# A change to a kernel

A Trainium2 kernel in raw Bass. Each change is traced through the code before it is run; then its result is given, and at the end why.

## The inputs

From the reference program:

~~~python
kernel_name = 'mk_seq_postln_d1_jaxref_r8_00a292'
~~~

The reference program's inputs, by name, type and shape:

~~~text
L0_attn_x: float32 [8, 512, 128]
L0_attn_W_in: float32 [128, 288]
L0_attn_w_conv: float32 [4, 1, 288]
L0_attn_b_conv: float32 [288]
L0_attn_theta: float32 [1, 1, 32, 4, 4]
L0_attn_decay_slopes: float32 [28]
L0_attn_anchor_slopes: float32 [4]
L0_attn_score_scale: float32 [32]
L0_attn_deriv_logits: float32 [3]
L0_attn_norm_scale: float32 [32]
L0_attn_W_re: float32 [16, 4]
L0_attn_W_im: float32 [16, 4]
L0_attn_W_out: float32 [128, 128]
L0_ffn_Wqkv: float32 [6, 128, 3072]
L0_ffn_q_scale: float32 [6, 64]
L0_ffn_k_scale: float32 [6, 64]
L0_ffn_Wo: float32 [6, 1024, 128]
L0_ffn_ln_g: float32 [6, 128]
L0_ffn_ln_b: float32 [6, 128]
L0_ffn_W1: float32 [6, 128, 682]
L0_ffn_b1: float32 [6, 682]
L0_ffn_W2: float32 [6, 341, 128]
L0_ffn_b2: float32 [6, 128]
~~~

## The kernel

This version passes the check below. Parts that the changes do not touch are left out, as marked.

~~~python
from contextlib import ExitStack
import numpy as np
import concourse.bass as bass
from concourse import mybir
F32 = mybir.dt.float32
BF16 = mybir.dt.bfloat16
F32R = mybir.dt.float32r
I32 = mybir.dt.int32
ALU = mybir.AluOpType
ACT = mybir.ActivationFunctionType
AX = mybir.AxisListType
P = 128
B, L, D = 8, 512, 128
TILES = L // P
K, H, M = 32, 4, 4
TAPS = 4
# ... lines 17 to 21 left out
DEPTH, HEADS, DH, WIN = 6, 16, 64, 32
DEPTH_RUN = DEPTH
INNER = HEADS * DH
PAIRS = HEADS // 2
HID = int(D * 4 * 2 / 3)
CHUNKS = [(c, min(P, HID - c)) for c in range(0, HID, P)]
PAD = WIN + 1
# ... lines 29 to 31 left out
def constants():
    f = np.float32
    ident = np.eye(P, dtype=f)
# ... lines 35 to 63 left out
        self.sem, self.names, self.at = sem, names, 0
# ... lines 65 to 76 left out
    def __init__(self, sem, per=1):
        self.sem, self.per = sem, per
# ... lines 79 to 88 left out
    for _ in range(3):
# ... lines 90 to 95 left out
def state_space_layer(nc, a, XT, X1T, ident):
    ORDER = [c + 4 * i for c in range(4) for i in range(2)]
    with ExitStack() as ctx:
        def sb(name, shape, dt=F32):
            return ctx.enter_context(nc.sbuf_tensor("a_" + name, shape, dt))
        def sem(name):
            return ctx.enter_context(nc.semaphore("a_" + name))
        bank = [ctx.enter_context(nc.psum_tensor(f"a_bank{i}", [P, 512], F32)) for i in range(8)]
        xin, xtok = sb("xin", [P, B, L]), sb("xtok", [P, B, TILES, D])
        w_in, w_out = sb("w_in", [P, TOTAL]), sb("w_out", [P, D])
        taps, bias = sb("taps", [P, 3, TAPS]), sb("bias", [P, 3])
        theta, logit = sb("theta", [P, P, M]), sb("logit", [P, 3])
        top, weights, total = sb("top", [P, 1]), sb("weights", [P, 3]), sb("total", [P, 1])
# ... lines 109 to 158 left out
        PROJ, VALUES, SPREAD, OUT = {2: 0, 0: 1, 1: 0}, 1, 2, 3
        CUM, MAPPED, SQUARES = [4, 5], 6, 7
# ... lines 161 to 172 left out
        def ways(engine, own, r, feat, sums, norm):
# ... lines 174 to 178 left out
            def before(steps, name, need=True):
# ... lines 180 to 203 left out
        def _(sp):
# ... lines 205 to 210 left out
        def _(dve):
# ... lines 212 to 239 left out
            dve.tensor_scalar(time_w[:, :], time_w[:, :], soft[:, 8:9], None, ALU.mult).then_inc(vector_ready, 1)
            dve.tensor_scalar(w16[:, 0:4], w16[:, 0:4], nscale[:, 0:1], None, ALU.mult)
            dve.tensor_scalar(w16[:, 4:8], w16[:, 4:8], nscale[:, 1:2], None, ALU.mult).then_inc(vector_ready, 1)
# ... lines 243 to 252 left out
            def body(r, feat, sums, norm):
                after, before, do = ways(dve, dve_s, r, feat, sums, norm)
# ... lines 255 to 341 left out
        def _(act):
# ... lines 343 to 346 left out
            act.activation(soft[:, 1:2], soft[:, 0:1], ACT.Exp, scale=-1.0).then_inc(scalar_ready, 1)
# ... lines 348 to 350 left out
            act.activation(time_w[:, :], time_w[:, :], ACT.Exp, scale=-1.0).then_inc(scalar_ready, 1)
            act.wait_ge(setup_done, 1)
            def body(r, feat, sums, norm):
                after, before, do = ways(act, act_s, r, feat, sums, norm)
# ... lines 355 to 366 left out
                def whole_turns(t):
# ... lines 368 to 370 left out
                    do(f"feat_whole{t}", lambda: act.activation(whole[:, t % 2, :], phase[:, t % 2, :], ACT.Identity, bias=magic[:, 0:1]))
                def sin_cos(t):
                    after(dve_s, f"feat_turn_abs{t}")
                    do(f"feat_sin{t}", lambda: act.activation(sin[:, t, :], turn[:, t % 2, :], ACT.Sin, scale=-TWO_PI))
                    do(f"feat_cos{t}", lambda: act.activation(cos[:, t, :], turn_abs[:, t % 2, :], ACT.Sin, scale=-TWO_PI, bias=quarter[:, 0:1]))
# ... lines 376 to 381 left out
                do("feat_values", lambda: act.activation(values[:, :, :].rearrange("p t c -> p (t c)"), bank[VALUES][:, :], ACT.Identity))
# ... lines 383 to 395 left out
                before(dve_s, f"feat_im{TILES - 1}", feat)
                do("feat_g", lambda: act.activation(g_tok[:, :, :].rearrange("p t c -> p (t c)"), bank[VALUES][:, :], ACT.Identity))
# ... lines 398 to 402 left out
                do("norm_stored", lambda: act.activation(slot(XT, r, 2)[:, PAD:], bank[OUT][:, :], ACT.Identity))
                do("norm_kept", lambda: act.activation(slot(X1T, r, 2), bank[OUT][:, :], ACT.Identity))
# ... lines 405 to 413 left out
        def _(pe):
# ... lines 415 to 420 left out
            def body(r, feat, sums, norm):
                after, before, do = ways(pe, pe_s, r, feat, sums, norm)
# ... lines 423 to 425 left out
                def cumulate(k):
# ... lines 427 to 429 left out
                    def products():
                        for t in range(TILES):
                            cols, rows = slice(P * t, P * t + P), slice(P * c, P * c + P)
                            mm = pe.matmul(bank[CUM[k % 2]][:, cols], moments[:, t, rows], late[:, 0:P], start=True, stop=(t == 0))
                            if t:
                                earlier = tiles_before[:, t - 2, rows] if t >= 2 else moments[:, 0, rows]
                                mm = pe.matmul(bank[CUM[k % 2]][:, cols], earlier, late[:, P:2 * P], start=False, stop=True)
                        return mm
# ... lines 438 to 446 left out
                def turn_tiles(name, to, source):
                    def products():
                        for t in range(TILES):
                            mm = pe.transpose(bank[to][:, P * t:P * t + P], source(t), ident[:, :])
                        return mm
                    do(name, products)
                def out_products():
                    for t in range(TILES):
                        mm = pe.matmul(bank[OUT][:, P * t:P * t + P], yg[:, P * t:P * t + P], w_out[:, :], start=True, stop=True)
                    return mm
                before(act_s, "feat_g", feat)
                before(act_s, "feat_z1", feat)
                project(0)
                project(2)
                before(act_s, "sum_num6", sums)
                before(dve_s, f"feat_im{TILES - 1}", sums)
                before(pool_s, "feat_before1", sums)
# ... lines 464 to 466 left out
                before(act_s, "sum_num7", sums)
                cumulate(1)
                before(dve_s, "sum_yg", sums)
# ... lines 470 to 477 left out
                before(act_s, "norm_kept", norm)
                do("norm_out", out_products)
                before(dve_s, "sum_ms", sums)
# ... lines 481 to 484 left out
                before(dve_s, "feat_den", feat)
# ... lines 486 to 503 left out
        def _(pool):
            pool.sem_inc(pool_s.sem, ONE)
            def body(r, feat, sums, norm):
                after, before, do = ways(pool, pool_s, r, feat, sums, norm)
# ... lines 508 to 512 left out
                def phases(t):
# ... lines 514 to 516 left out
                    else:
                        before(dve_s, f"feat_turn{t + 2}", feat)
                    do(f"feat_phase{t}", lambda: pool.tensor_tensor(
                        phase[:, t % 2, :].rearrange("p (c m) -> p c m", m=M), theta[:, :, :],
                        values[:, t, :].unsqueeze(2).to_broadcast([P, P, M]), ALU.mult))
# ... lines 522 to 534 left out
def attention_layers(nc, a, XT, ident):
    with ExitStack() as ctx:
        def sb(name, shape, dt=F32):
            return ctx.enter_context(nc.sbuf_tensor("b_" + name, shape, dt))
# ... lines 539 to 541 left out
        scores = ctx.enter_context(nc.psum_tensor("b_scores", [P, 2, 512], F32))
        turned = [ctx.enter_context(nc.psum_tensor(f"b_turned{i}", [P, 4, P], F32)) for i in range(2)]
        mix = ctx.enter_context(nc.psum_tensor("b_mix", [P, 2, 512], F32))
        wqk = sb("wqk", [P, 2 * INNER])
        w_hi, w_lo = sb("w_hi", [P, 2 * INNER], F32R), sb("w_lo", [P, 2 * INNER], F32R)
        wvT, wo = sb("wvT", [DH, HEADS, D]), sb("wo", [DH, HEADS, D])
        wvo = sb("wvo", [P, HEADS, D])
        w1_wide = 2 * HID + P - CHUNKS[-1][1]
        w1_hi, w1_lo = sb("w1_hi", [P, w1_wide], F32R), sb("w1_lo", [P, w1_wide], F32R)
        w2 = sb("w2", [P, len(CHUNKS), D])
        vectors, vec = sb("vectors", [P, DEPTH, 9]), sb("vec", [P, 9])
        B1, B1_GATE, LN_G, LN_B, B2 = 0, 3, 6, 7, 8
        rope, qk_scale = sb("rope", [P, TILES, 2, 2, DH]), sb("qk_scale", [P, 2, 2, DH])
        table = sb("table", [P, TILES, 2, 2, DH])
        mask = sb("mask", [P, 2, 512], BF16)
        ident16 = sb("ident16", [P, P], BF16)
        xs = sb("xs", [P, 2, WIN + P])
        doubled = sb("doubled", [P, 2, TILES, 2, 2 * WIN])
# ... lines 560 to 565 left out
        qT, kT = sb("qT", [P, PAIRS, P]), sb("kT", [P, 2, PAIRS, 2, WIN + P])
        top, total = sb("top", [P, HEADS]), sb("total", [P, HEADS])
        prob, probT = sb("prob", [P, HEADS, 2 * WIN]), sb("probT", [P, PAIRS, P])
        y = sb("y", [P, PAIRS, 2, P])
        xn_hi, xn_lo = sb("xn_hi", [P, L], F32R), sb("xn_lo", [P, L], F32R)
        hid = sb("hid", [P, 3, L])
        mask32 = hid[:, 0:2, :]
        xf, xn, xnT = hid[:, 0, :], hid[:, 1, :].rearrange("p (t d) -> p t d", d=D), hid[:, 2, :]
# ... lines 574 to 583 left out
        low_staged = event("low_staged")
        tokens_doubled = event("tokens_doubled")
        qk_projected = event("qk_projected", 4)
        squared = event("squared", 4)
        rotated = event("rotated", 4)
        squares_summed = event("squares_summed", 4)
        norm_step = event("norm_step", 4)
        logged, rooted = event("logged"), event("rooted")
        rope_summed, normed = event("rope_summed", 4), event("normed", 4)
# ... lines 593 to 595 left out
        top_found, subtracted = event("top_found", 2), event("subtracted", 2)
        exped = event("exped", 2)
        totalled, inverted, weighed = event("totalled", 2), event("inverted"), event("weighed", 2)
        p_turned, p_placed = event("p_turned", 2), event("p_placed", 2)
        keys_turned, keys_placed = event("keys_turned"), event("keys_placed")
        mixed, placed = event("mixed", 4), event("placed", 4)
        attn_projected, attn_added = event("attn_projected"), event("attn_added")
        f_staged, f_turned, f_copied = event("f_staged"), event("f_turned"), event("f_copied")
        f_norm_step, f_normed = event("f_norm_step", 4), event("f_normed")
        f_back, f_scaled = event("f_back"), event("f_scaled", 2)
# ... lines 606 to 609 left out
        f_out, f_added = event("f_out"), event("f_added")
        flat = lambda x: x[:, :, :].rearrange("p c t -> p (c t)")
        gate_in = [scores[:, 0, :], flat(turned[0]), scores[:, 0, :]]
        value_in = [scores[:, 1, :], flat(turned[1]), scores[:, 1, :]]
        def wait(engine, ev, rounds, part=None):
            engine.wait_ge(ev.sem, ev.value(rounds, part))
        def lags(t, prev, new):
            return new, (new or t < 1) and (prev or t >= 1), (new or t < 2) and (prev or t >= 2)
        def norm_columns(prev, t, cur, n, it):
            return slice(0 if cur else 32, 32 + TILES if prev and t == 3 else 32), n if cur else it * TILES
# ... lines 620 to 634 left out
        def at_slot(x, s):
            return XT[x, s, :] if isinstance(s, int) else XT[x, bass.ds(s, 1), :].rearrange("p o t -> p (o t)")
        b1 = a["b1"]
        fixed = [(rope[:, :, :, :, :].rearrange("p t q c d -> p (t q c d)"), a["rope"]),
                 (mask32[:, :, :].rearrange("p n c -> p (n c)"), a["mask"]),
                 (vectors[:, :, LN_G], a["ln_g"]), (vectors[:, :, LN_B], a["ln_b"]), (vectors[:, :, B2], a["b2"])]
        for c, (c0, rows) in enumerate(CHUNKS):
# ... lines 642 to 645 left out
        def _(sp):
# ... lines 647 to 650 left out
            with sp.Fori(0, DEPTH_RUN) as layer:
# ... lines 652 to 654 left out
                wait(sp, tables_made, layer - 1)
                sp.dma_start(qk_scale[:, :, :, :].rearrange("p q c d -> p (q c d)"),
                             one(a["qk_scale"]).rearrange("o p n -> p (o n)")).then_inc(scale_loaded.sem, 16)
                wait(sp, wvo_made, layer - 1)
                sp.dma_start(wvT[:, :, :], one(a["WvT"]).rearrange("o p h n -> p (o h) n")).then_inc(wvo_loaded.sem, 16)
                sp.dma_start(wo[:, :, :], one(a["Wo"]).rearrange("o (h p) n -> p (o h) n", p=DH)).then_inc(wvo_loaded.sem, 16)
                wait(sp, weights_split, layer)
                sp.dma_start(wqk[:, 0:2 * HID], one(a["W1"]).rearrange("o p n -> p (o n)")).then_inc(w1_loaded.sem, 16)
                wait(sp, f_out, layer * B - 1)
                sp.dma_start(w2[:, 0:2, :], a["W2"][bass.ds(layer, 1), 0:2 * P].rearrange("o (c p) n -> p (o c) n", p=P)).then_inc(w2_loaded.sem, 16)
# ... lines 665 to 671 stand in the diff
                dve.sem_inc(ev.sem, 2 * ev.per)
            for x in (w1_hi, w1_lo):
                dve.memset(x[:, 2 * HID:].bitcast(F32), 0.0)
            dve.memset(vectors[:, :, :], 0.0).then_inc(fixed_made.sem, 1)
            dve.memset(kT[:, 0, :, :, :].rearrange("p c n t -> p (c n t)"), 0.0)
            dve.memset(kT[:, 1, :, :, :].rearrange("p c n t -> p (c n t)"), 0.0).then_inc(fixed_made.sem, 1)
            dve.wait_ge(fixed_loaded.sem, 16 * len(fixed))
            dve.tensor_copy(ident16[:, :], ident[:, :])
            dve.tensor_copy(mask[:, :, :], mask32[:, :, :]).then_inc(fixed_made.sem, 1)
            def make_vec(layer):
                rd = layer * B - 1
                for ev in (hidden, f_scaled, gated):
                    wait(dve, ev, rd)
                src = vectors[:, layer, :] if isinstance(layer, int) else vectors[:, bass.ds(layer, 1), :].rearrange("p o c -> p (o c)")
                dve.tensor_copy(vec[:, :], src).then_inc(vec_made.sem, 1)
                wait(dve, vec_made, layer)
            def make_b2(layer):
                dve.tensor_copy(b2[:, :], vec[:, B2:B2 + 1]).then_inc(b2_made.sem, 1)
                wait(dve, b2_made, layer)
            def body(layer, it, s, before, older, first, new, ahead, following, second=False):
                prev = before is not None
                if first:
                    dve.wait_ge(qkv_loaded.sem, layer * 16 + 16)
                    wait(dve, qk_projected, it * TILES - 1)
                    for j in range(4):
                        cols = slice(512 * j, 512 * j + 512)
# ... lines 698 to 701 left out
                    wait(dve, rotated, it * TILES - 1)
                    for q in range(2):
                        for c in range(2):
                            tb = dve.tensor_tensor(table[:, :, q, c, :], rope[:, :, q, c, :],
                                                   qk_scale[:, q, c, :].unsqueeze(1).to_broadcast([P, TILES, DH]), ALU.mult)
                    tb.then_inc(tables_made.sem, 1)
                    wait(dve, tables_made, layer)
                    if not prev:
                        make_vec(layer)
                        make_b2(layer)
                for t in range(TILES):
                    cur, l1, l2 = lags(t, prev, new)
                    n = it * TILES + t
                    i = t % 2
                    def add_attention():
                        if (new or t < 3) and (prev or t >= 3):
                            wait(dve, attn_projected, n - 3)
                            at = PAD + P * ((t - 3) % TILES)
                            x = at_slot(slice(0, P), s if t >= 3 else before)[:, at:at + P]
                            dve.tensor_tensor(x, x, mix[:, 0, 0:P], ALU.add).then_inc(attn_added.sem, 1)
                    if cur:
                        wait(dve, qk_turned, n - 2)
                        for j in range(4):
                            kind = j // 2
                            wait(dve, squared, n, j)
                            heads = proj[j % 2][:, :].rearrange("p (h c d) -> p h c d", c=2, d=DH // 2)
                            cos = table[:, t, kind, 0, :].rearrange("p (c d) -> p c d", c=2).unsqueeze(1).to_broadcast([P, 8, 2, DH // 2])
                            sin = table[:, t, kind, 1, :].rearrange("p (c d) -> p c d", c=2).unsqueeze(1).to_broadcast([P, 8, 2, DH // 2])
                            dve.tensor_tensor(qk[:, i, j, :].rearrange("p (h c d) -> p h c d", c=2, d=DH // 2), heads, cos, ALU.mult)
                            wait(dve, rope_summed, n - 1, j)
                            dve.tensor_tensor(other[:, j, :].rearrange("p (h c d) -> p h c d", c=2, d=DH // 2),
                                              heads[:, :, ::-1, :], sin, ALU.mult).then_inc(rotated.sem, 1)
                            for k in (() , (0, 1), (), (2, 3))[j]:
                                dve.tensor_reduce(ss[:, 8 * k:8 * k + 8], sq[:, k, :].rearrange("p (h d) -> p h d", d=DH),
                                                  AX.X, ALU.add).then_inc(squares_summed.sem, 1)
                        wait(dve, squares_summed, n)
                    cols, round = norm_columns(prev, t, cur, n, it)
                    if prev and t == 3:
                        wait(dve, f_copied, it - 1)
                        for k in range(TILES):
                            st = dve.bn_stats(stats[:, k, :], xn[:, k, :])
# ... lines 743 to 751 left out
                    if cur or prev and t == 3:
                        x, y, h = ss[:, cols], inv[:, i, cols], half[:, cols]
                        dve.scalar_tensor_tensor(out=x, in0=x, scalar=1e-24, in1=x, op0=ALU.max, op1=ALU.max).then_inc(norm_step.sem, 1)
                    add_attention()
                    if older is not None and t == 0:
                        wait(dve, f_out, it - 2)
                        z = at_slot(slice(0, P), older)[:, PAD:]
                        dve.scalar_tensor_tensor(out=z, in0=mix[:, 1, :], scalar=b2[:, 0:1], in1=z,
# ... lines 760 to 763 left out
                    half_heads = lambda x, j: x[:, 8 * j:8 * j + 8]
                    wide = lambda x, j: half_heads(x, j).unsqueeze(2).to_broadcast([P, 8, 2 * WIN])
                    s3 = [scores[:, j, :].rearrange("p (h k) -> p h k", k=2 * WIN) for j in range(2)]
                    if l1:
                        for j in range(2):
                            wait(dve, scored, n - 1, j)
                            dve.tensor_reduce(half_heads(top, j), s3[j], AX.X, ALU.max).then_inc(top_found.sem, 1)
                    if cur or prev and t == 3:
                        wait(dve, rooted, round)
                        dve.scalar_tensor_tensor(out=h, in0=y, scalar=-0.5, in1=y, op0=ALU.mult, op1=ALU.mult).then_inc(norm_step.sem, 1)
                        wait(dve, norm_step, round, 1)
                        dve.tensor_tensor(h, h, x, ALU.mult).then_inc(norm_step.sem, 1)
                        wait(dve, norm_step, round, 2)
                        dve.scalar_tensor_tensor(out=y, in0=h, scalar=1.5, in1=y, op0=ALU.add, op1=ALU.mult).then_inc(norm_step.sem, 1)
                    if prev and t == 3:
                        wait(dve, norm_step, round, 3)
                        dve.scalar_tensor_tensor(out=shift[:, :], in0=mv[:, :, 0], scalar=-1.0, in1=inv[:, i, 32:],
                                                 op0=ALU.mult, op1=ALU.mult).then_inc(f_norm_step.sem, 1)
                    def hide(c):
                        rows = CHUNKS[c][1]
                        wait(dve, gated, it - 1, c)
                        wait(dve, f_value, it - 1, c)
                        dve.scalar_tensor_tensor(out=hid[0:rows, c, :], in0=value_in[c][0:rows], scalar=vec[0:rows, B1 + c:B1 + c + 1],
                                                 in1=hid[0:rows, c, :], op0=ALU.add, op1=ALU.mult).then_inc(hidden.sem, 1)
                    if l1:
                        for j in range(2):
                            wait(dve, top_found, n - 1, j)
                            wait(dve, p_turned, n - 2)
                            dve.tensor_tensor(half_heads(prob, j), s3[j], wide(top, j), ALU.subtract).then_inc(subtracted.sem, 1)
# ... lines 793 to 804 stand in the diff
                        for c in range(len(CHUNKS)):
                            hide(c)
                        if first:
                            make_vec(layer)
                    if first and t == 3:
                        dve.wait_ge(w1_loaded.sem, layer * 16 + 16)
                        dve.tensor_copy(w1_hi[:, 0:2 * HID], wqk[:, 0:2 * HID]).then_inc(w1_split.sem, 1)
                        wait(dve, w1_split, layer, 0)
                        dve.tensor_tensor(w1_lo[:, 0:2 * HID], wqk[:, 0:2 * HID], w1_hi[:, 0:2 * HID].bitcast(F32), ALU.subtract).then_inc(w1_split.sem, 1)
            rounds(dve, body)
        @blk.scalar
        def _(act):
            for ev in (staged, logged, rooted, squared, qk_placed, carried, exped, p_placed, keys_placed, placed, wvo_placed, f_staged, f_copied, f_normed, f_scaled, gated):
                act.sem_inc(ev.sem, 2 * ev.per)
            act.preload_act_table_set("natural_log_exp_and_others")
            wait(act, fixed_made, 0)
            def body(layer, it, s, before, older, first, new, ahead, following, second=False):
                prev = before is not None
                for t in range(TILES):
                    cur, l1, l2 = lags(t, prev, new)
                    n = it * TILES + t
                    i = t % 2
                    def stage(t, s):
                        n = it * TILES + t
                        wait(act, tokens_doubled, n - 2)
                        wait(act, low_staged, n - 2)
                        wait(act, qk_projected, n - 2)
                        for h in range(2):
                            ch = slice(DH * h, DH * h + DH)
                            at = PAD - WIN + P * (t % TILES) - h
                            cp = act.activation(xs[ch, t % 2, :], at_slot(ch, s)[:, at:at + WIN + P], ACT.Identity)
                        cp.then_inc(staged.sem, 1)
                        wait(act, staged, n, 0)
                        act.activation(x_hi[:, t % 2, :], xs[:, t % 2, WIN:], ACT.Identity).then_inc(staged.sem, 1)
                    def square(j, t):
                        n = it * TILES + t
                        wait(act, qk_projected, n, j)
                        wait(act, squares_summed, n - 1, j)
                        act.activation(sq[:, j, :], proj[j % 2][:, :], ACT.Square).then_inc(squared.sem, 1)
                    def place_qk(p):
                        o, j = (t - 1) % 2, TURNS[p]
                        wait(act, qk_turned, n - 1, p)
                        pairs = slice(4 * (j % 2), 4 * (j % 2) + 4)
                        if j < 2:
                            cp = act.activation(qT[:, pairs, :], turned[j % 2][:, :, :], ACT.Identity)
                        else:
                            for h in range(2):
                                ch = slice(DH * h, DH * h + DH)
                                cp = act.activation(kT[ch, o, pairs, h, WIN:], turned[j % 2][ch, :, :], ACT.Identity)
                        cp.then_inc(qk_placed.sem, 1)
                    def place(j):
# ... lines 856 to 859 left out
                        act.activation(y[:, :, h, WIN * w0:WIN * w0 + 2 * WIN].rearrange("p c (w q) -> p w c q", q=WIN),
                                       mix[:, h, :].rearrange("p (w c q) -> p w c q", w=2, q=WIN), ACT.Identity).then_inc(placed.sem, 1)
                    def open_gate(c):
                        rows = CHUNKS[c][1]
                        wait(act, f_gate, it - 1, c)
                        act.activation(hid[0:rows, c, :], gate_in[c][0:rows], ACT.Gelu,
                                       bias=vec[0:rows, B1_GATE + c:B1_GATE + c + 1]).then_inc(gated.sem, 1)
                    if cur and t == 0 and not ahead:
                        stage(0, s)
                        square(0, 0)
                        square(1, 0)
                    if l1:
                        place_qk(0)
                        place_qk(1)
                    if cur and t < TILES - 1:
                        stage(t + 1, s)
                    elif cur and following is not None:
                        stage(TILES, following)
# ... lines 878 to 883 stand in the diff
                    if l2:
# ... lines 885 to 897 stand in the diff
                        act.activation(log[:, cols], ss[:, cols], ACT.Ln).then_inc(logged.sem, 1)
                        wait(act, logged, round)
                        wait(act, normed, round - 2)
                        act.activation(inv[:, i, cols], log[:, cols], ACT.Exp, scale=-0.5).then_inc(rooted.sem, 1)
                    if l1:
                        o = (t - 1) % 2
                        wait(act, qk_placed, n - 1)
                        act.activation(kT[:, 1 - o, :, :, 0:WIN].rearrange("p c n t -> p (c n) t"),
                                       kT[:, o, :, :, P:].rearrange("p c n t -> p (c n) t"), ACT.Identity).then_inc(carried.sem, 1)
                    if prev and t == 3:
                        wait(act, f_norm_step, it - 1)
                        for k in range(TILES):
                            cp = act.activation(xn[:, k, :], xn[:, k, :], ACT.Identity, scale=inv[:, i, 32 + k:33 + k], bias=shift[:, k:k + 1])
                        cp.then_inc(f_normed.sem, 1)
# ... lines 912 to 941 stand in the diff
                            wait(act, wvo_made, layer, j)
                            act.activation(wvo[:, 4 * j:4 * j + 4, :], turned[j % 2][:, :, :], ACT.Identity).then_inc(wvo_placed.sem, 1)
# ... lines 944 to 950 stand in the diff
                    n, i = it * TILES + t, t % 2
# ... lines 952 to 962 stand in the diff
                        tokens = xs[:, i, WIN * w:WIN * w + 2 * WIN].unsqueeze(1).to_broadcast([P, 2, 2 * WIN])
                        cp = pool.tensor_copy(doubled[:, i, w, :, :], tokens)
                    cp.then_inc(tokens_doubled.sem, 1)
                    for j in range(4):
                        wait(pool, rotated, n, j)
                        pool.tensor_tensor(qk[:, i, j, :], qk[:, i, j, :], other[:, j, :], ALU.add).then_inc(rope_summed.sem, 1)
                        if j == 1 and (t < TILES - 1 or following is not None):
                            stage_low(t + 1)
                    wait(pool, norm_step, n)
                    for j in TURNS:
                        wait(pool, rope_summed, n, j)
# ... lines 974 to 979 stand in the diff
            for ev in (qk_projected, qk_turned, scored, p_turned, keys_turned, mixed, attn_projected, wvo_made,
                       f_turned, f_back, f_gate, f_value, f_out):
                pe.sem_inc(ev.sem, 2 * ev.per)
            wait(pe, fixed_made, 0)
            def body(layer, it, s, before, older, first, new, ahead, following, second=False):
                prev = before is not None
                for t in range(TILES):
                    cur, l1, l2 = lags(t, prev, new)
                    n = it * TILES + t
                    l3 = (new or t < 3) and (prev or t >= 3)
                    i = t % 2
                    def project(j, t):
                        n, i = it * TILES + t, t % 2
                        cols = slice(512 * j, 512 * j + 512)
                        if first and t == 0:
                            wait(pe, weights_split, layer, 2 * j + 1)
                        if j == 0:
                            wait(pe, low_staged, n)
                        if j >= 2:
                            wait(pe, rotated, n, j - 2)
                        elif j == 1:
                            wait(pe, rotated, n - 1, 3)
                        else:
                            wait(pe, rotated, n - 1, 2)
# ... lines 1004 to 1006 left out
                    def turn_qk(p):
                        j = TURNS[p]
                        wait(pe, normed, n - 1, p)
                        if p >= 2:
                            wait(pe, qk_placed, n - 1, p - 2)
                        elif p == 0:
                            wait(pe, keys_placed, n - 1)
                        elif l3:
                            wait(pe, p_placed, n - 3)
                        if p < 2 and prev and t == 0:
# ... lines 1017 to 1024 stand in the diff
                    def mix_windows(w0):
                        for w in (w0, w0 + 1):
                            for h in range(2):
                                half = slice(DH * h, DH * h + DH)
                                if w0 and w == w0:
                                    wait(pe, placed, n - 2, h)
                                mm = pe.matmul(mix[:, h, 256 * (w - w0):256 * (w - w0) + 256].rearrange("p (c q) -> p c q", q=WIN),
                                               keys[half, (t - 2) % TILES, w, :], probT[half, :, WIN * w:WIN * w + WIN],
                                               start=True, stop=True)
                                if w > w0:
                                    mm.then_inc(mixed.sem, 1)
                    def score(j):
# ... lines 1037 to 1039 left out
                        wait(pe, subtracted, n - 2, j)
                        if prev and t == 0:
# ... lines 1042 to 1044 left out
                        for c in range(4):
                            for w in range(TILES):
                                q = slice(WIN * w, WIN * w + WIN)
                                mm = pe.matmul(scores[q, j, P * c:P * c + P].rearrange("p (n k) -> p n k", n=2), qT[:, 4 * j + c, q],
                                               kT[:, (t - 1) % 2, 4 * j + c, :, WIN * w:WIN * w + 2 * WIN],
                                               start=False, stop=True, skip_group_check=True)
                        mm.then_inc(scored.sem, 1)
                    def map_heads(h, pairs=range(PAIRS)):
                        if first and t == 3:
                            wait(pe, wvo_placed, layer)
                        wait(pe, placed, n - 3, 2 + h)
                        for c in pairs:
                            mm = pe.matmul(mix[:, 0, 0:P], wvo[:, 2 * c + h, :], y[:, c, h, :],
                                           start=(h == 0 and c == 0), stop=(h == 1 and c == PAIRS - 1))
                        if h and c == PAIRS - 1:
                            mm.then_inc(attn_projected.sem, 1)
                    def feed():
                        wait(pe, w1_split, layer - 1 if first else layer)
                        wait(pe, f_scaled, it - 1, 0)
                        wait(pe, subtracted, n - 1 if l1 else it * TILES - 1)
                        for c, (c0, _) in enumerate(CHUNKS):
                            if c == 1:
                                wait(pe, f_scaled, it - 1)
                                wait(pe, keys_placed, n if new else it * TILES - 1)
# ... lines 1069 to 1071 left out
                            for out, at in ((gate_in[c], HID + c0), (value_in[c], c0)):
                                pe.matmul(out, w1_hi[:, at:at + P], xn_hi[:, :], start=True, stop=False)
                                pe.matmul(out, w1_lo[:, at:at + P], xn_hi[:, :], start=False, stop=False)
                            if c == 1:
                                wait(pe, f_low, it - 1)
                            for low in ((), (0, 1), (2,))[c]:
                                b0 = CHUNKS[low][0]
                                pe.matmul(gate_in[low], w1_hi[:, HID + b0:HID + b0 + P], xn_lo[:, :], start=False, stop=True).then_inc(f_gate.sem, 1)
                                pe.matmul(value_in[low], w1_hi[:, b0:b0 + P], xn_lo[:, :], start=False, stop=True).then_inc(f_value.sem, 1)
                    if cur and t == 0 and not ahead:
                        project(0, 0)
                        project(1, 0)
                    if l1:
                        turn_qk(0)
                        turn_qk(1)
                    if l3:
                        map_heads(0)
                    if older is not None and t == 0:
                        wait(pe, placed, n - 3 if l3 else (it - 1) * TILES - 1)
                        pe.wait_ge(w2_loaded.sem, (layer - 1 if first or second else layer) * 32 + 32)
                        for c, (c0, rows) in enumerate(CHUNKS):
# ... lines 1093 to 1098 stand in the diff
                    if l1:
                        turn_qk(2)
                        turn_qk(3)
                    if l3:
                        map_heads(1)
                    if l2:
                        for j in range(2):
                            wait(pe, weighed, n - 2, j)
                            wait(pe, qk_placed, n - 1 if l1 else n - 2, 2 + j)
                            for c in range(4):
                                pr = prob[:, 8 * j + 2 * c:8 * j + 2 * c + 2, :].rearrange("p h k -> p (h k)")
                                mm = pe.transpose(turned[j][:, c, :], pr, ident[:, :])
                            mm.then_inc(p_turned.sem, 1)
                    if l1:
                        score(0)
                        score(1)
                    if l2:
# ... lines 1116 to 1121 stand in the diff
                    if cur and (t < TILES - 1 or following is not None):
                        project(0, t + 1)
                        project(1, t + 1)
                    if cur:
                        wait(pe, tokens_doubled, n)
                        if l2:
                            wait(pe, p_placed, n - 2, 0)
                        elif l1:
                            wait(pe, qk_placed, n - 1, 2)
# ... lines 1131 to 1142 stand in the diff
                        for k in range(TILES):
                            mm = pe.transpose(turned[1][:, k, :], xn[:, k, :], ident[:, :])
                        mm.then_inc(f_back.sem, 1)
                    if l2:
                        mix_windows(2)
                    if prev and t == 3:
                        feed()
                    if first and t == 2:
                        pe.wait_ge(wvo_loaded.sem, layer * 32 + 32)
                        for j in range(4):
                            if j >= 2:
# ... lines 1154 to 1161 stand in the diff
                                mm = pe.matmul(turned[j % 2][:, c, :], wvT[:, 4 * j + c, :], wo[:, 4 * j + c, :], start=True, stop=True)
                            mm.then_inc(wvo_made.sem, 1)
            rounds(pe, body)
def final_norm(nc, a, XT, X1T, ident, out):
    with ExitStack() as ctx:
        def sb(name, shape, dt=F32):
            return ctx.enter_context(nc.sbuf_tensor("c_" + name, shape, dt))
        def sem(name):
            return ctx.enter_context(nc.semaphore("c_" + name))
        bank = [ctx.enter_context(nc.psum_tensor(f"c_bank{i}", [P, TILES, D], F32)) for i in range(2)]
        total, tok = sb("total", [P, 2, L]), sb("tok", [P, 2, TILES, D])
        stats, mv = sb("stats", [P, TILES, 6]), sb("mv", [P, TILES, 2])
        dev, eps, pause = sb("dev", [P, TILES]), sb("eps", [P, 1]), sb("pause", [P, 1])
        added, turned, deviation = sem("added"), sem("turned"), sem("deviation")
# ... lines 1176 to 1181 left out
        def _(dve):
            dve.sem_inc(steps.sem, ONE + len(steps.names))
            dve.memset(eps[:, :], LN_EPS)
            with dve.Fori(0, B // 2) as s2:
# ... lines 1186 to 1189 left out
                for q in range(2):
                    s = s2 * 2 + q
                    dve.wait_ge(turned, s + 3)
# ... lines 1193 to 1200 left out
                    for t in range(TILES):
                        step(dve.tensor_scalar(tok[:, q, t, :], bank[q][:, t, :], mv[:, t, 0:1], dev[:, t:t + 1],
                                               ALU.subtract, ALU.mult), f"norm{t}{q}", False)
        @blk.gpsimd
        def _(pool):
            pool.sem_inc(turned, 2)
            with pool.Fori(0, B // 2) as s2:
                for q in range(2):
                    s = s2 * 2 + q
                    pool.wait_ge(turned, s + 1)
                    pool.tensor_tensor(total[:, q, :], XT[:, bass.ds(s, 1), PAD:].rearrange("p o t -> p (o t)"),
                                       X1T[:, bass.ds(s, 1), :].rearrange("p o t -> p (o t)"), ALU.add).then_inc(added, 1)
        @blk.scalar
        def _(act):
            with act.Fori(0, B // 2) as s2:
                for q in range(2):
                    act.wait_ge(steps.sem, steps.count(s2 + 1, f"mean{TILES - 1}{q}"))
                    act.activation(dev[:, :], mv[:, :, 1], ACT.Sqrt, bias=eps[:, 0:1]).then_inc(deviation, 1)
        @blk.tensor
        def _(pe):
            with pe.Fori(0, B // 2) as s2:
                for q in range(2):
# ... lines 1223 to 1225 left out
                    for t in range(TILES):
                        mm = pe.transpose(bank[q][:, t, :], total[:, q, P * t:P * t + P], ident[:, :])
                    mm.then_inc(turned, 1)
        @blk.sync
        def _(sp):
# ... lines 1231 to 1239 left out
def build(nc, a, out, layers=True):
    with ExitStack() as ctx:
        XT = ctx.enter_context(nc.sbuf_tensor("XT", [P, B, SPAN], F32))
        X1T = ctx.enter_context(nc.sbuf_tensor("X1T", [P, B, L], F32))
        ident = ctx.enter_context(nc.sbuf_tensor("ident", [P, P], F32))
        state_space_layer(nc, a, XT, X1T, ident)
        if layers:
            attention_layers(nc, a, XT, ident)
        final_norm(nc, a, XT, X1T, ident, out)
def lay_out(x):
# ... lines 1250 to 1253 left out
    back = np.concatenate([qk[..., DH // 2:], qk[..., :DH // 2]], -1)
    qk = np.stack([qk, back], 2)
    W2 = g["L0_ffn_W2"]
    d = dict(
# ... lines 1258 to 1264 left out
        WvT=f(g["L0_ffn_Wqkv"][:, :, 2 * INNER:].reshape(DEPTH, D, HEADS, DH).transpose(0, 3, 2, 1)), qk_scale=f(np.broadcast_to(qk.reshape(DEPTH, 1, -1), (DEPTH, P, qk[0].size))),
# ... lines 1266 to 1269 left out
def kernel(**inputs):
# ... lines 1271 to 1276 left out
    out = nc.dram_tensor("out_dram", (B, L, D), F32, kind="ExternalOutput").ap()
# ... lines 1278 to 1280 left out
~~~

## The check

Each version is built for the chip and then run in the instruction-level simulator with its race detector on. The run must end, and the outputs must be finite and agree with the reference within bounds. A version can fail by a data race, a semaphore race, a deadlock, NaN or inf, wrong values, a read of memory that it has not written, or a refusal by the build. The simulator fills memory that was never written with NaN and refuses most reads of bytes that still belong to an earlier tile.

## Change 1, to the kernel above

~~~diff
--- before.py
+++ after.py
@@ -665,7 +665,7 @@
                 sp.dma_start(w2[0:CHUNKS[2][1], 2, :], a["W2"][bass.ds(layer, 1), 2 * P:HID].rearrange("o p n -> p (o n)")).then_inc(w2_loaded.sem, 16)
         @blk.vector
         def _(dve):
-            credit = (rotated, squares_summed, norm_step, top_found, subtracted, totalled, inverted, weighed,
+            credit = (rotated, squares_summed, norm_step, top_found, subtracted, totalled, inverted,
                       attn_added, f_norm_step, hidden, f_added, tables_made, vec_made, b2_made, fixed_made,
                       weights_split, w1_split, f_low)
             for ev in credit:
@@ -793,12 +793,12 @@
                     if l1:
                         for j in range(2):
                             wait(dve, exped, n - 1, j)
+                            if j == 0:
+                                wait(dve, weighed, n - 2)
                             dve.tensor_reduce(half_heads(total, j), half_heads(prob, j), AX.X, ALU.add).then_inc(totalled.sem, 1)
                         wait(dve, totalled, n - 1)
                         dve.reciprocal(total[:, :], total[:, :]).then_inc(inverted.sem, 1)
                         wait(dve, inverted, n - 1)
-                        for j in range(2):
-                            dve.tensor_tensor(half_heads(prob, j), half_heads(prob, j), wide(total, j), ALU.mult).then_inc(weighed.sem, 1)
                     if prev and t == 3:
                         wait(dve, f_scaled, it - 1)
                         dve.tensor_tensor(xn_lo[:, :], xnT, xn_hi[:, :].bitcast(F32), ALU.subtract).then_inc(f_low.sem, 1)
@@ -878,6 +878,9 @@
                     if cur:
                         square(2, t)
                         square(3, t)
+                    if prev and t == 3:
+                        wait(act, f_turned, it - 1)
+                        act.activation(xn[:, :, :].rearrange("p t d -> p (t d)"), mix[:, 1, :], ACT.Identity).then_inc(f_copied.sem, 1)
                     if l1:
                         place_qk(2)
                         place_qk(3)
@@ -885,13 +888,6 @@
                         for j in range(2):
                             wait(act, p_turned, n - 2, j)
                             act.activation(probT[:, 4 * j:4 * j + 4, :], turned[j][:, :, :], ACT.Identity).then_inc(p_placed.sem, 1)
-                    if prev and t == 2:
-                        wait(act, attn_added, it * TILES - 1)
-                        wait(act, f_out, it - 2)
-                        for h in range(2):
-                            ch = slice(DH * h, DH * h + DH)
-                            cp = act.activation(xf[ch, :], at_slot(ch, before)[:, PAD - h:PAD - h + L], ACT.Identity)
-                        cp.then_inc(f_staged.sem, 1)
                     if cur or prev and t == 3:
                         cols, round = norm_columns(prev, t, cur, n, it)
                         wait(act, norm_step, round, 0)
@@ -912,30 +908,42 @@
                     if l2:
                         place(0)
                         place(1)
+                    def scale_norm(x):
+                        wait(act, f_back, it - 1)
+                        act.activation(x, flat(turned[1]), ACT.Identity, scale=vec[:, LN_G:LN_G + 1],
+                                       bias=vec[:, LN_B:LN_B + 1]).then_inc(f_scaled.sem, 1)
+                    if prev and t == 3:
+                        scale_norm(xn_hi[:, :])
                     if l1:
                         for j in range(2):
                             wait(act, subtracted, n - 1, j)
                             act.activation(prob[:, 8 * j:8 * j + 8, :], prob[:, 8 * j:8 * j + 8, :], ACT.Exp).then_inc(exped.sem, 1)
-                    if cur and (t < TILES - 1 or following is not None):
+                    if cur and (t < TILES - 1 or following is not None) and not (prev and t == 3):
                         square(0, t + 1)
                         square(1, t + 1)
                     if cur:
                         wait(act, keys_turned, n)
                         act.activation(keys[:, t, :, :].rearrange("p w d -> p (w d)"), flat(turned[0]), ACT.Identity).then_inc(keys_placed.sem, 1)
-                    if prev and t == 2:
-                        wait(act, f_turned, it - 1)
-                        act.activation(xn[:, :, :].rearrange("p t d -> p (t d)"), flat(turned[1]), ACT.Identity).then_inc(f_copied.sem, 1)
                     if prev and t == 3:
-                        wait(act, f_back, it - 1)
-                        for x in (xn_hi[:, :], xnT):
-                            act.activation(x, flat(turned[1]), ACT.Identity, scale=vec[:, LN_G:LN_G + 1],
-                                           bias=vec[:, LN_B:LN_B + 1]).then_inc(f_scaled.sem, 1)
+                        scale_norm(xnT)
+                        act.preload_act_table_set("gelu_and_others")
                     if l2:
                         place(2)
                         place(3)
+                    if prev and t == 2:
+                        wait(act, attn_added, it * TILES - 1)
+                        wait(act, f_out, it - 2)
+                        for h in range(2):
+                            ch = slice(DH * h, DH * h + DH)
+                            cp = act.activation(xf[ch, :], at_slot(ch, before)[:, PAD - h:PAD - h + L], ACT.Identity)
+                        cp.then_inc(f_staged.sem, 1)
                     if prev and t == 3:
-                        for c in range(len(CHUNKS)):
-                            open_gate(c)
+                        open_gate(0)
+                        open_gate(1)
+                        if cur and following is not None:
+                            square(0, t + 1)
+                            square(1, t + 1)
+                        open_gate(2)
                         act.preload_act_table_set("natural_log_exp_and_others")
                     if first and t == 2:
                         for j in range(4):
@@ -944,7 +952,7 @@
             rounds(act, body)
         @blk.gpsimd
         def _(pool):
-            for ev in (low_staged, tokens_doubled, rope_summed, normed):
+            for ev in (low_staged, tokens_doubled, rope_summed, normed, weighed):
                 pool.sem_inc(ev.sem, 2 * ev.per)
             def body(layer, it, s, before, older, first, new, ahead, following, second=False):
                 def stage_low(t):
@@ -952,11 +960,8 @@
                     wait(pool, staged, n)
                     wait(pool, qk_projected, n - 2)
                     pool.tensor_tensor(x_lo[:, i, :], xs[:, i, WIN:], x_hi[:, i, :].bitcast(F32), ALU.subtract).then_inc(low_staged.sem, 1)
-                for t in range(TILES if new else 0):
-                    n = it * TILES + t
-                    i = t % 2
-                    if t == 0 and not ahead:
-                        stage_low(0)
+                prev = before is not None
+                def prepare(t, n, i):
                     wait(pool, keys_turned, n - 2)
                     pool.tensor_tensor(pool_pause[:, :], ident[:, 0:1], ident[:, 0:1], ALU.add)
                     for w in range(TILES):
@@ -974,6 +979,22 @@
                         x = qk[:, i, j, :].rearrange("p (h d) -> p h d", d=DH)
                         pool.tensor_tensor(x, x, inv[:, i, 8 * j:8 * j + 8].unsqueeze(2).to_broadcast([P, 8, DH]),
                                            ALU.mult).then_inc(normed.sem, 1)
+                def weigh(n):
+                    wait(pool, inverted, n - 1)
+                    for j in range(2):
+                        x = prob[:, 8 * j:8 * j + 8, :]
+                        pool.tensor_tensor(x, x, total[:, 8 * j:8 * j + 8].unsqueeze(2).to_broadcast([P, 8, 2 * WIN]),
+                                           ALU.mult).then_inc(weighed.sem, 1)
+                for t in range(TILES):
+                    cur, l1, _ = lags(t, prev, new)
+                    n = it * TILES + t
+                    i = t % 2
+                    if cur and t == 0 and not ahead:
+                        stage_low(0)
+                    if cur:
+                        prepare(t, n, i)
+                    if l1:
+                        weigh(n)
             rounds(pool, body)
         @blk.tensor
         def _(pe):
@@ -1017,8 +1038,6 @@
                             wait(pe, (gated, hidden)[p], it - 2, 1)
                         if p < 2 and first and t == 3:
                             wait(pe, wvo_placed, layer, 2 + p)
-                        if p == 1 and prev and t == 3:
-                            wait(pe, f_copied, it - 1)
                         for c in range(4):
                             mm = pe.transpose(turned[j % 2][:, c, :], qk[:, (t - 1) % 2, j, P * c:P * c + P], ident[:, :])
                         mm.then_inc(qk_turned.sem, 1)
@@ -1093,6 +1112,12 @@
                             wait(pe, hidden, it - 2, c)
                             mm = pe.matmul(mix[:, 1, :], w2[0:rows, c, :], hid[0:rows, c, :], start=(c == 0), stop=(c == 2))
                         mm.then_inc(f_out.sem, 1)
+                    if prev and t == 3:
+                        wait(pe, f_staged, it - 1)
+                        wait(pe, placed, n - 3)
+                        for k in range(TILES):
+                            mm = pe.transpose(mix[:, 1, P * k:P * k + P], xf[:, P * k:P * k + P], ident[:, :])
+                        mm.then_inc(f_turned.sem, 1)
                     if cur:
                         project(2, t)
                         project(3, t)
@@ -1116,6 +1141,8 @@
                         wait(pe, p_placed, n - 2)
                         wait(pe, keys_placed, n - 2)
                         wait(pe, attn_added, n - 3)
+                        if prev and t == 3:
+                            wait(pe, f_copied, it - 1)
                         if older is not None and t == 0:
                             wait(pe, f_added, it - 2)
                         mix_windows(0)
@@ -1131,12 +1158,6 @@
                         for w in range(TILES):
                             mm = pe.transpose(turned[0][:, w, :], doubled[:, i, w, :, :].rearrange("p r k -> p (r k)"), ident[:, :])
                         mm.then_inc(keys_turned.sem, 1)
-                    if prev and t == 2:
-                        wait(pe, f_staged, it - 1)
-                        wait(pe, p_placed, n - 2 if l2 else it * TILES - 1)
-                        for k in range(TILES):
-                            mm = pe.transpose(turned[1][:, k, :], xf[:, P * k:P * k + P], ident[:, :])
-                        mm.then_inc(f_turned.sem, 1)
                     if prev and t == 3:
                         wait(pe, f_normed, it - 1)
                         wait(pe, p_placed, n - 2 if l2 else it * TILES - 1)
@@ -1154,8 +1175,6 @@
                                 wait(pe, wvo_placed, layer, j - 2)
                             elif j == 0:
                                 wait(pe, keys_placed, n)
-                            elif prev:
-                                wait(pe, f_copied, it - 1)
                             else:
                                 wait(pe, p_placed, n - 2)
                             for c in range(4):
~~~

### Trace

1. The hunks in order.
 - DVE: `weighed` leaves `credit`.
 - DVE: a `wait(dve, weighed, n - 2)` goes in before the first `total` reduce, and the `prob` multiply goes.
 - ACT: the xn copy (`f_copied`) moves from t == 2 to t == 3 and reads `mix[:, 1, :]`.
 - ACT: the `xf` staging moves within t == 2 to after place(3).
 - ACT: `f_scaled` splits around the exps, squares of t + 1 are delayed, and a gelu table preload is added.
 - Pool: takes the `weighed` credit and gains `prepare` and `weigh`.
 - PE: the `f_copied` wait in `turn_qk` goes.
 - PE: the `f_turned` transposes move to t == 3 and write `mix[:, 1]`, behind waits on `f_staged` and `placed, n - 3`.
 - PE: an `f_copied` wait goes in before `mix_windows(0)`.
 - PE: the old transposes go, and so does the `f_copied` wait in the wvo loop.

2. `weighed` credit. The producer is now `pool.tensor_tensor(...).then_inc(weighed.sem, 1)`, twice a round, with credit 2 * 2 = 4 added by Pool. DVE adds nothing any more, so there is one incrementing engine, and counts per round are unchanged.

3. Could `total` be overwritten while Pool reads it? For tile m = n - 1, Pool waits `inverted, n - 1`, then reads `total`. DVE's next reduce is for tile m + 1 and waits `weighed` for tile m, in full. `prob` is next written by the subtract, behind `p_turned, n - 2`. PE issues that transpose only after `weighed, n - 2`. The operands are SBUF, which Pool may use. Both multiplies keep each partition in place, so the Trainium skill's GPSIMD warning about reading another core's partitions is not met. Closed.

4. Could Pool's order cycle? In step t, `prepare` needs the rotations and `inv` of tile n, and `weigh` needs `inverted, n - 1`. DVE issues the rotations of tile n, then the norm steps, then the sums of tile n - 1. Its `weighed, n - 2` needs Pool's previous step only. PE needs `weighed, n - 2` in step t, also Pool's previous step. No cycle there.

5. `xf`, `xn`, `xnT` are hid[:, 0], hid[:, 1], hid[:, 2]. Staging waits `f_out, it - 2`, after PE has read the old hid, and `attn_added, it * TILES - 1`, after the last tile of `before` was added. The xn copy follows on the same queue and waits `f_turned`. open_gate(0) comes after that, so `xf` has been read. open_gate(1) overwrites xn after `f_back`. open_gate(2) waits `f_gate` part 2, which PE reaches only after `f_low`, so DVE has read xnT. These hold.

6. Bank of `mix[:, 1]`, middle trip, new and prev true, n = 4it + 3. Its users are mix_windows with h = 1, `f_out` at t == 0, and now the transposes. mix_windows of tile n - 3 ran in step t = 2, and ACT's four `place` calls for it make `placed, n - 3` full. The DVE read of `f_out` is closed by `f_added, it - 2` before mix_windows(0) at t == 0. After the transposes, mix_windows(0) of tile n - 2 waits `f_copied, it - 1`. The 512 fp32 columns fill one 2 KiB bank. The middle trip is ordered.

7. ACT order at t == 3, new: could `scale_norm(xn_hi)` ahead of the exps lock up? It waits `f_back`. PE before f_back needs `weighed, n - 2` (Pool, earlier step), `subtracted, n - 2`, `p_placed, n - 2` (ACT, earlier in this step), `rotated` of n through squares 2 and 3 (earlier), `low_staged, n + 1` (staged earlier), `keys_turned` inputs from Pool, and `f_normed` (earlier). None needs `exped, n - 1`. The delayed squares of t + 1 serve DVE's next step only, while `feed` needs `f_low`, which DVE issues after the sums of tile n - 1, fed by exps already ahead of the gates. No cycle in the steady state.

8. First trip: it = 0 has before None, so the new t == 3 block is skipped on PE and ACT. `weigh` runs from t = 1 by `l1`. At n = 1, `weighed, -1` is met by the credit.

9. Last trip: is there a body with `prev` true and `new` false? `rounds` is left out, but the printed lines treat that case: `feed()`, called only under `prev and t == 3`, has `wait(pe, keys_placed, n if new else it * TILES - 1)`. The last sequence's feed-forward also needs a trip after its own attention. In that trip `lags` gives l2 = (new or t < 2) and ..., so true at t = 0, 1 and false at t = 2, 3.

10. Count `placed` there. ACT calls `place` only under `if l2`, for tile n - 2. At t = 0 that is tile 4it - 2, at t = 1 tile 4it - 1. Nothing later adds to it. The final value is that of round 4it - 1: taking the credit 2 * 4 = 8 as two rounds, 8 + 4 * 4it.

11. The new block on PE at t == 3 reads `wait(pe, placed, n - 3)` with n = 4it + 3, thus round 4it, a tile of a sequence that does not exist in this trip. It asks for four increments beyond the final value. With it = 48 (6 layers of 8), round 192 is demanded, and round 191 is the last made. The neighbouring waits carry the guard this one lacks: `placed, n - 3 if l3 else (it - 1) * TILES - 1`, and `p_placed, n - 2 if l2 else it * TILES - 1`.

12. Could the hidden `value` let it through? `wait(pe, placed, n - 2, h)` sits before mix_windows(2) and must mean part h of that very round, after place(h) and before place(2 + h). A lookup one round looser would leave the passing kernel's bank reuse unordered. So round 4it is really required.

13. Consequence: PE stops before the transposes, `f_turned` never rises, and ACT stops at `wait(act, f_turned, it - 1)`. DVE stops at `f_copied`. No engine raises `placed` again.

14. Table sets: Square and Identity run between the gates under `gelu_and_others`. The Trainium skill says cheap functions appear in every set, and the back end places the needed loads. No earlier fault is seen.

15. Weighing: steady-state bank and buffer reuse is ordered, while the unguarded `placed, n - 3` in the draining trip is unmet on every schedule. The forecast is a hang at the last sequence's t == 3.

Verdict before the run: it deadlocks (chance of passing: 6 in 100).

### Result

The version deadlocked.

~~~text
DeadlockException: Deadlock detected!
simulate(): machine quiescent with 27 timeline(s) still parked — deadlock:
  core 0 I-14522: parked on SemWait { wait: SyncWait { sync_type: semaphore, id: 152, ant_name: Some("b_placed"), wait_mode: sem_ge_imm, wait_value: Some(780), wait_reg: None }, receive_overhead_ns: 29 }
  core 0 I-14578: parked on SemWait { wait: SyncWait { sync_type: semaphore, id: 97, ant_name: Some("barrier_Pool_Activation_PE_DVE_SP_release"), wait_mode: sem_ge_imm, wait_value: Some(1), wait_reg: None }, receive_overhead_ns: 0 }
  core 0 I-14580: parked on SemWait { wait: SyncWait { sync_type: semaphore, id: 96, ant_name: Some("barrier_Pool_Activation_PE_DVE_SP_gather"), wait_mode: sem_ge_imm, wait_value: Some(4), wait_reg: None }, receive_overhead_ns: 8 }
  core 0 I-4945: parked on SemWait { wait: SyncWait { sync_type: semaphore, id: 157, ant_name: Some("b_f_copied"), wait_mode: sem_ge_imm, wait_value: Some(50), wait_reg: None }, receive_overhead_ns: 7 }
[cut]
~~~

## Trying a fix

Steps 10 and 11 found this fault. `b_placed` parked at 780 is round 192, 8 + 4 * 193, while tiles 0 to 191 leave 776. `b_f_copied` parked at 50 fits round 47, thus it = 48; the rest is cut. The draining trip needs round `it * TILES - 1`.

~~~diff
--- before.py
+++ after.py
@@ -1115,5 +1115,5 @@
                     if prev and t == 3:
                         wait(pe, f_staged, it - 1)
-                        wait(pe, placed, n - 3)
+                        wait(pe, placed, n - 3 if l3 else it * TILES - 1)
                         for k in range(TILES):
                             mm = pe.transpose(mix[:, 1, P * k:P * k + P], xf[:, P * k:P * k + P], ident[:, :])
~~~

At t == 3 with `prev` true, `l3` equals `new`, so middle trips keep round n - 3. The draining trip asks for 776, which place(3) of tile 191 reaches at t == 1, and that is the last read of `mix[:, 1]` before the transposes. The new `f_copied` wait under `l2` is skipped there, harmlessly. The remaining risk is a race hidden in the drain's tail or in the left-out final norm handover; it looks small. Chance of passing: 88 in 100.

The patched version passed the check.

The pass confirms that the guarded wait cures the fault: the draining trip ends and no second fault shows in the check, though the patched version was not run on a chip. Where `l3` holds the wait is unchanged, so no overlap and no part of the change is given up. That `place(3)` reads `mix[:, 1]` is inferred from the `placed` waits, since the lines that set `h` in `place` are left out. No run tested Pool's weighing, the split `f_scaled` or the delayed squares alone.

## Why change 1 failed

The rule comes from the code: a wait may name only a round that the credit covers or that some engine can reach while that wait is still closed. Before the change the transposes stood at t == 2 and wrote `turned[1]` behind `wait(pe, p_placed, n - 2 if l2 else it * TILES - 1)`, which kept that rule in the draining trip. A chip would hang too, since no instruction is left to supply the four increments; not run.

The trace in hindsight. The forecast was right, with the right cause. Steps 9 to 11 decided it: the draining trip, the final `placed` count and the missing guard.

Step 14 is false at "Square and Identity run between the gates": only `square(0, t + 1)` and `square(1, t + 1)` stand between them; the Identity calls of `place` come before `open_gate(0)`.

Step 9 inferred the trip, since `rounds` is left out, and steps 10 and 12 inferred `value`; the printed counts fit both inferences. The pass of the patched version shows no second fault for the check in the moved blocks or in Pool's weighing.

To carry over. When a wait is added to a software pipeline or moves to another step of it, compute the round it names in each kind of trip, the draining one included, and compare it with the last round that the credit and the producer can reach without that wait, using the guards on neighbouring waits as a guide.
